# A change to a kernel

A Trainium2 kernel in Tile for eight cores. Each change is traced through the code before it is run; then its result is given, and at the end why.

## The inputs

From the reference program:

~~~python
kernel_name = 'mk_sandwich_d1_jaxref_r4_2397e0'
~~~

The reference program's inputs, by name, type and shape, before any split over the cores:

~~~text
L0_attn_h_t: bfloat16 [4, 2048, 512]
L0_attn_Wc: bfloat16 [512, 128]
L0_attn_bc: bfloat16 [128]
L0_attn_Wcq: bfloat16 [128, 512]
L0_attn_bcq: bfloat16 [512]
L0_attn_Wqr: bfloat16 [128, 256]
L0_attn_bqr: bfloat16 [256]
L0_attn_Wckv: bfloat16 [512, 128]
L0_attn_bckv: bfloat16 [128]
L0_attn_Wck: bfloat16 [128, 512]
L0_attn_bck: bfloat16 [512]
L0_attn_Wkr: bfloat16 [512, 256]
L0_attn_bkr: bfloat16 [256]
L0_attn_Wv: bfloat16 [128, 512]
L0_attn_bv: bfloat16 [512]
L0_attn_Wo: bfloat16 [512, 512]
L0_attn_bo: bfloat16 [512]
L0_ffn_gate_w: bfloat16 [64, 512]
L0_ffn_gate_up_proj: bfloat16 [64, 512, 384]
L0_ffn_down_proj: bfloat16 [64, 192, 512]
L0_ffn_shared_gate_w: bfloat16 [384, 512]
L0_ffn_shared_up_w: bfloat16 [384, 512]
L0_ffn_shared_down_w: bfloat16 [512, 384]
~~~

## The kernel

This version passes the check below.

~~~python
import numpy as np
import ml_dtypes
import concourse.bass as bass
import concourse.tile as tile
from concourse import mybir
BF = mybir.dt.bfloat16
F32 = mybir.dt.float32
I32 = mybir.dt.int32
ALU = mybir.AluOpType
ACTF = mybir.ActivationFunctionType
AX = mybir.AxisListType
GROUPS = [list(range(8))]
BIG = 1e15
SCALER = 1.0 / float(np.sqrt(48.0))
P = 128
NT = 8
EPS = 1e-5
def input_shard_spec():
    c8 = ("core_a", "core_b", "hbm")
    return {
        "L0_ffn_gate_up_proj": (c8, None, None),
        "L0_ffn_down_proj": (c8, None, None),
    }
def _consts():
    bf = ml_dtypes.bfloat16
    c = {}
    c["ident"] = np.eye(128)
    ind = np.zeros((128, 16, 4))
    for X in range(2):
        for r in range(4):
            ind[64 * X + 48 + r, :, r] = 1
    c["ind"] = ind.reshape(128, 64)
    sel = np.zeros((128, 16, 64))
    for h in range(16):
        for d in range(16):
            sel[(h % 6) * 16 + d, h, 32 + d] = 1
        for r in range(4):
            for r2 in range(4):
                if r2 != r:
                    sel[97 + r, h, 48 + r2] = -BIG
    c["sel"] = sel.reshape(128, 1024)
    ax = np.zeros((128, 1024))
    ax[96] = 1
    for r in range(4):
        ax[97 + r] = (np.arange(1024) % 4) == r
    c["ax"] = ax
    e0 = np.zeros((128, 128))
    e0[0] = 1
    c["e0"] = e0
    c["slt"] = np.triu(np.ones((128, 128)), 1)
    c["iota"] = np.tile(np.arange(128.0), (128, 1))
    seg = np.ones((128, 8, 64))
    seg[:, :, 0] = 0
    c["seg"] = seg.reshape(128, 512)
    c["pcol"] = np.arange(128.0).reshape(128, 1)
    names, off, parts = {}, 0, []
    for k, v in c.items():
        names[k] = (off, v.shape[1])
        off += v.shape[1]
        parts.append(v)
    return np.concatenate(parts, 1).astype(bf), names
def kernel(tc, ins, outs):
    nc = tc.nc
    out = outs[0][:, :, :]
    g = {k.replace("L0_attn_", "").replace("L0_ffn_", ""): v[tuple(slice(None) for _ in v.shape)] for k, v in ins.items()}
    x_in = g["h_t"].flatten_outer_dims().rearrange("(p T) f -> p T f", T=64)
    cdata, cn = _consts()
    cdram = nc.inline_tensor(cdata, name="cpack")
    sdata = np.stack([np.arange(128.0), np.arange(128.0) + 1, np.full(128, -0.5), np.full(128, EPS)], 1).astype(np.float32)
    sdram = nc.inline_tensor(sdata, name="cscol")
    v_dram = nc.dram_tensor("v_dram", [1024, 512], BF)
    o_dram = nc.dram_tensor("o_dram", [1024, 512], BF)
    xag = nc.dram_tensor("xag", [8, NT, P, 512], BF)
    part = nc.dram_tensor("part", [64 * P, 512], BF)
    part_rows = part[:, :]
    part4 = part[0:8192, :].rearrange("(r w p) f -> r w p f", r=8, p=P)
    oag = nc.dram_tensor("oag", [8, NT, P, 512], BF)
    from contextlib import ExitStack
    with ExitStack() as st:
        cp = st.enter_context(tc.tile_pool(name="const", bufs=1))
        wp = st.enter_context(tc.tile_pool(name="w", bufs=1))
        bp = st.enter_context(tc.tile_pool(name="big", bufs=1))
        sp = st.enter_context(tc.tile_pool(name="sm", bufs=4))
        tp = st.enter_context(tc.tile_pool(name="tmp", bufs=3))
        ep = st.enter_context(tc.tile_pool(name="exp", bufs=2))
        pst = st.enter_context(tc.tile_pool(name="pst", bufs=1, space=bass.MemoryType.PSUM))
        psm = st.enter_context(tc.tile_pool(name="psm", bufs=2, space=bass.MemoryType.PSUM))
        psb = st.enter_context(tc.tile_pool(name="psb", bufs=2, space=bass.MemoryType.PSUM))
        psg = st.enter_context(tc.tile_pool(name="psg", bufs=1, space=bass.MemoryType.PSUM))
        pid = nc.sync.partition_id()
        x_sb = bp.tile([P, NT, 512], BF, name="x_sb")
        for w in range(0, NT, 2):
            nc.sync.dma_start(out=x_sb[:, w:w + 2, :], in_=x_in[:, bass.ds(pid * 8 + w, 2), :])
        call = cp.tile([P, cdata.shape[1]], BF, name="call")
        nc.scalar.dma_start(out=call[:, 0:128], in_=cdram[:, 0:128])
        scol = cp.tile([P, 4], F32, name="scol")
        nc.scalar.dma_start(out=scol[:], in_=sdram[:, :])
        C = {k: call[:, o:o + n] for k, (o, n) in cn.items()}
        ident = C["ident"]
        def load(name, shape, src, eng=nc.sync):
            t = wp.tile(shape, BF, name=name)
            eng.dma_start(out=t[:], in_=src)
            return t
        Wc = load("Wc", [P, 4, 128], g["Wc"].rearrange("(k p) n -> p k n", p=P), nc.scalar)
        Wckv = load("Wckv", [P, 4, 128], g["Wckv"].rearrange("(k p) n -> p k n", p=P), nc.scalar)
        Wkr = wp.tile([P, 4, 288], BF, name="Wkr")
        nc.gpsimd.memset(Wkr[:, :, 256:288], 0.0)
        nc.scalar.dma_start(out=Wkr[:, :, 0:256], in_=g["Wkr"].rearrange("(k p) n -> p k n", p=P))
        nc.scalar.dma_start(out=call[:, 128:], in_=cdram[:, 128:])
        nc.scalar.preload_act_table_set("natural_log_exp_and_others")
        Wv = load("Wv", [P, 512], g["Wv"][:, :])
        bvb = wp.tile([P, 512], BF, name="bvb")
        nc.gpsimd.memset(bvb[:], 0.0)
        nc.sync.dma_start(out=bvb[0:1, :], in_=g["bv"].rearrange("(o n) -> o n", o=1))
        WQ = wp.tile([P, 16, 64], BF, name="WQ")
        WK = wp.tile([P, 16, 64], BF, name="WK")
        nc.gpsimd.memset(WQ[:, :, 48:64], 0.0)
        nc.gpsimd.memset(WK[:, :, 32:64], 0.0)
        nc.sync.dma_start(out=WQ[:, :, 0:32], in_=g["Wcq"].rearrange("p (h d) -> p h d", h=16))
        nc.sync.dma_start(out=WQ[:, :, 32:48], in_=g["Wqr"].rearrange("p (h d) -> p h d", h=16))
        nc.sync.dma_start(out=WK[:, :, 0:32], in_=g["Wck"].rearrange("p (h d) -> p h d", h=16))
        SelA = C["sel"].rearrange("p (h d) -> p h d", h=16)
        nc.sync.dma_start(out=SelA[96:97, :, 0:32], in_=g["bck"].rearrange("(o h d) -> o h d", o=1, h=16))
        nc.sync.dma_start(out=SelA[96:97, :, 32:48], in_=g["bkr"].rearrange("(o h d) -> o h d", o=1, h=16))
        qb = wp.tile([P, 16], BF, name="qb")
        nc.gpsimd.memset(qb[:], 0.0)
        bcol = wp.tile([P, 2], BF, name="bcol")
        with nc.allow_non_contiguous_dma(reason="bias columns"):
            nc.sync.dma_start(out=bcol[:, 0:1], in_=g["bc"].rearrange("(p o) -> p o", o=1))
            nc.sync.dma_start(out=bcol[:, 1:2], in_=g["bckv"].rearrange("(p o) -> p o", o=1))
            for X in range(2):
                nc.sync.dma_start(out=qb[64 * X:64 * X + 32, :], in_=g["bcq"].rearrange("(h d) -> d h", h=16))
                nc.sync.dma_start(out=qb[64 * X + 32:64 * X + 48, :], in_=g["bqr"].rearrange("(h d) -> d h", h=16))
        Wo = load("Wo", [P, 4, 512], g["Wo"].rearrange("(k p) n -> p k n", p=P))
        bos = wp.tile([1, 512], BF, name="bos")
        nc.sync.dma_start(out=bos[:], in_=g["bo"].rearrange("(o n) -> o n", o=1))
        gw = load("gw", [64, 512], g["gate_w"][:, :])
        sgu = bp.tile([P, 6, 512], BF, name="sgu")
        nc.sync.dma_start(out=sgu[:, 0:3, :], in_=g["shared_gate_w"].rearrange("(c p) n -> p c n", p=P))
        nc.sync.dma_start(out=sgu[:, 3:6, :], in_=g["shared_up_w"].rearrange("(c p) n -> p c n", p=P))
        sdw = bp.tile([P, 4, 384], BF, name="sdw")
        nc.sync.dma_start(out=sdw[:], in_=g["shared_down_w"].rearrange("(c p) n -> p c n", p=P))
        zt = bp.tile([P, 512], BF, name="zt")
        nc.gpsimd.memset(zt[:], 0.0)
        def transpose4(dst, src, n=4, rows=P, eng=None):
            pt = pst.tile([P, 4, 128], BF, name="pt")
            for j in range(n):
                nc.tensor.transpose(pt[:, j, 0:rows], src[0:rows, j * 128:(j + 1) * 128], ident[0:rows, 0:rows])
            (eng or nc.vector.tensor_copy)(dst, pt[:, 0:n, 0:rows])
        def act_copy(o, i):
            nc.scalar.activation(o, i, ACTF.Copy)
        def rstd_of(src, mv, rs):
            st6 = sp.tile([P, 6], F32, name="st6")
            nc.vector.bn_stats(st6[:], src)
            nc.vector.bn_aggr(mv, st6[:])
            ve = sp.tile([P, 1], F32, name="ve")
            nc.vector.tensor_scalar(ve[:], mv[:, 1:2], EPS, None, ALU.add)
            nc.gpsimd.tensor_tensor(rs, ve[:], scol[:, 2:3], ALU.pow)
        def act_rstd(rs, var, scale):
            nc.scalar.activation(rs, var, ACTF.Ln, bias=scol[:, 3:4], scale=scale)
            nc.scalar.activation(rs, rs, ACTF.Exp, scale=-0.5)
        xnT = bp.tile([P, 4, 1024], BF, name="xnT", tag="s6")
        mvs = [None] * NT
        rss = [None] * NT
        for w in range(NT + 1):
            if w < NT:
                mvs[w] = sp.tile([P, 2], F32, name="mv")
                rss[w] = sp.tile([P, 1], F32, name="rs")
                st6 = sp.tile([P, 6], F32, name="st6")
                nc.vector.bn_stats(st6[:], x_sb[:, w, :])
                nc.vector.bn_aggr(mvs[w][:], st6[:])
                act_rstd(rss[w][:], mvs[w][:, 1:2], 1.0)
            if w:
                v = w - 1
                xn = tp.tile([P, 512], BF, name="xn", tag="xn")
                nc.vector.tensor_scalar(xn[:], x_sb[:, v, :], mvs[v][:, 0:1], rss[v][:], ALU.subtract, ALU.mult)
                transpose4(xnT[:, :, v * P:(v + 1) * P], xn[:], eng=act_copy if v % 2 else None)
        bcf = wp.tile([P, 2], F32, name="bcf")
        nc.vector.tensor_copy(bcf[:], bcol[:])
        QB = wp.tile([P, 16, 4], BF, name="QB")
        nc.vector.tensor_tensor(QB[:], C["ind"].rearrange("p (h r) -> p h r", h=16), qb[:].unsqueeze(2).to_broadcast([P, 16, 4]), ALU.add)
        cqT = bp.tile([P, 1024], BF, name="cqT")
        ckvT = bp.tile([P, 1024], BF, name="ckvT")
        krT = bp.tile([P, 3, 1024], BF, name="krT")
        nc.gpsimd.tensor_copy(krT[96:128, :, :], C["ax"][96:128, :].unsqueeze(1).to_broadcast([32, 3, 1024]))
        def latent(hh, which):
            sl = slice(hh * 512, hh * 512 + 512)
            pm = psm.tile([P, 512], F32, name="pm")
            if which < 2:
                W, M, c0 = (Wckv, Wc)[which], 128, 0
            else:
                W, M, c0 = Wkr, 96, 96 * (which - 2)
            for k in range(4):
                nc.tensor.matmul(pm[0:M, :], W[:, k, c0:c0 + M], xnT[:, k, sl], start=(k == 0), stop=(k == 3))
            if which == 0:
                nc.scalar.activation(ckvT[:, sl], pm[:], ACTF.Identity, bias=bcf[:, 1:2])
            elif which == 1:
                nc.scalar.activation(cqT[:, sl], pm[:], ACTF.Identity, bias=bcf[:, 0:1])
            else:
                nc.vector.tensor_copy(krT[0:96, which - 2, sl], pm[0:96, :])
        V2 = bp.tile([P, 128, 33], BF, name="V2", tag="s5")
        nc.gpsimd.memset(V2[:, :, 32:33], 1.0)
        vsrc = v_dram[:, :].rearrange("(g t) (j d) -> (t j) g d", t=8, j=16)
        for hh in range(2):
            latent(hh, 0)
            for w in range(4 * hh, 4 * hh + 4):
                pm = psm.tile([P, 512], F32, name="pm")
                nc.tensor.matmul(pm[:], ckvT[:, w * P:(w + 1) * P], Wv[:], start=True, stop=False)
                nc.tensor.matmul(pm[:], C["e0"], bvb[:], start=False, stop=True)
                vt = tp.tile([P, 512], BF, name="vt", tag="oT")
                (nc.vector.tensor_copy if w % 2 else act_copy)(vt[:], pm[:])
                nc.sync.dma_start(out=v_dram[w * P:(w + 1) * P, :], in_=vt[:])
            nc.sync.dma_start(out=V2[:, hh * 64:hh * 64 + 64, 0:32], in_=vsrc[:, hh * 64:hh * 64 + 64, :])
        for which in range(1, 5):
            for hh in range(2):
                latent(hh, which)
        GU = wp.tile([P, 8, 4, 384], BF, name="GU")
        DN = wp.tile([96, 8, 2, 512], BF, name="DN")
        for e in range(0, 8, 2):
            nc.sync.dma_start(out=GU[:, e:e + 2, :, :], in_=g["gate_up_proj"][e:e + 2].rearrange("e (k p) n -> p e k n", p=P))
            nc.sync.dma_start(out=DN[:, e:e + 2, :, :], in_=g["down_proj"][e:e + 2].rearrange("e (k p) n -> p e k n", p=96))
        pz = part[:, :].rearrange("(c p j) f -> c p j f", p=P, j=16)
        for c in range(pz.shape[0]):
            nc.sync.dma_start(out=pz[c], in_=zt[:].unsqueeze(1).to_broadcast([P, 16, 512]))
        qT = bp.tile([P, 512, 16], BF, name="qT", tag="s1")
        kT = bp.tile([P, 512, 16], BF, name="kT", tag="s2")
        for h2 in range(8):
            pq = psb.tile([P, 2, 512], F32, name="pb")
            for i in range(2):
                h = h2 * 2 + i
                for X in range(2):
                    nc.tensor.matmul(pq[64 * X:64 * X + 64, i, :], WQ[:, h, :], cqT[:, X * 512:X * 512 + 512], start=True, stop=True)
            nc.vector.tensor_tensor(qT[:, :, 2 * h2:2 * h2 + 2].rearrange("p (a r) h -> p h a r", r=4),
                                    pq[:].rearrange("p h (a r) -> p h a r", r=4),
                                    QB[:, 2 * h2:2 * h2 + 2, :].unsqueeze(2).to_broadcast([P, 2, 128, 4]), ALU.add)
            pk = psb.tile([P, 2, 512], F32, name="pb")
            for i in range(2):
                h = h2 * 2 + i
                for X in range(2):
                    o = pk[64 * X:64 * X + 64, i, :]
                    nc.tensor.matmul(o, WK[:, h, :], ckvT[:, X * 512:X * 512 + 512], start=True, stop=False)
                for X in range(2):
                    o = pk[64 * X:64 * X + 64, i, :]
                    nc.tensor.matmul(o, SelA[:, h, :], krT[:, h // 6, X * 512:X * 512 + 512], start=False, stop=True)
            act_copy(kT[:, :, 2 * h2:2 * h2 + 2].rearrange("p t h -> p h t"), pk[:])
        qf = qT[:].rearrange("p t h -> p (t h)")
        kf = kT[:].rearrange("p t h -> p (t h)")
        Pt = bp.tile([P, 2, 64, 64], BF, name="Pt", tag="s3")
        O_sb = bp.tile([P, 2, 2, 32, 32], BF, name="O_sb", tag="s4")
        units = [(0, 0), (0, 1), (1, 0), (1, 1)]
        mxs, mTs = [], []
        for n in range(4):
            mx = bp.tile([P, 64], BF, name=f"mx{n}")
            nc.gpsimd.memset(mx[:], 0.0)
            mxs.append(mx)
            mTs.append(bp.tile([P, 128], BF, name=f"mT{n}"))
        def s_part(n):
            X, u = units[n]
            rows = slice(64 * X, 64 * X + 64)
            for gb in (2 * u, 2 * u + 1):
                pscr = psb.tile([P, 2, 8, 64], F32, name="pb")
                for gi in range(16):
                    gg = gb * 16 + gi
                    for h in range(2):
                        b = (2 * gg + h) * 64
                        nc.tensor.matmul(pscr[64 * h:64 * h + 64, gi // 8, gi % 8, :], qf[rows, b:b + 64], kf[rows, b:b + 64], start=True, stop=True)
                nc.vector.tensor_reduce(mxs[n][:, gb * 16:gb * 16 + 16], pscr[:].rearrange("p a b c -> p (a b) c"), AX.X, ALU.max, negate=True)
        def sT_part(n):
            X, u = units[n]
            rows = slice(64 * X, 64 * X + 64)
            mT = mTs[n]
            pt = pst.tile([P, 4, 128], BF, name="pt")
            nc.tensor.transpose(pt[rows, 0, :], mxs[n][:], ident)
            nc.vector.tensor_copy(mT[rows, :], pt[rows, 0, :])
            for gb in (2 * u, 2 * u + 1):
                pscr = psb.tile([P, 2, 8, 64], F32, name="pb")
                for gi in range(16):
                    gg = gb * 16 + gi
                    col = 64 * X + gg
                    for h in range(2):
                        b = (2 * gg + h) * 64
                        nc.tensor.matmul(pscr[64 * h:64 * h + 64, gi // 8, gi % 8, :], kf[rows, b:b + 64], qf[rows, b:b + 64], start=True, stop=False)
                    for h in range(2):
                        nc.tensor.matmul(pscr[64 * h:64 * h + 64, gi // 8, gi % 8, :], ident[rows, col:col + 1].to_broadcast([64, 64]), mT[rows, 64 * h:64 * h + 64], start=False, stop=True)
                nc.scalar.activation(Pt[:, X, gb * 16:gb * 16 + 16, :], pscr[:].rearrange("p a b c -> p (a b) c"), ACTF.Exp, scale=SCALER)
        osink = o_dram[:, :].rearrange("(x gg gp h t) (i d) -> x gp (t i) h gg d", x=2, gg=32, gp=2, h=2, i=16)
        def av_part(n):
            X, u = units[n]
            for g0 in (32 * u, 32 * u + 16):
                pos = psb.tile([P, 2, 512], F32, name="pb")
                for gi in range(16):
                    gg = g0 + gi
                    for h in range(2):
                        rr = slice(64 * h, 64 * h + 64)
                        oo = 64 * (gi % 2)
                        c0 = (gi // 2) * 33
                        nc.tensor.matmul(pos[oo:oo + 64, h, c0:c0 + 33], Pt[rr, X, gg, :], V2[rr, X * 64 + gg, :], start=True, stop=True)
                pv = pos[:, :, 0:264].rearrange("p h (a b) -> p h a b", b=33)
                rc = sp.tile([P, 2, 8, 1], F32, name="rc")
                nc.vector.reciprocal(rc[:], pv[:, :, :, 32:33])
                nc.vector.tensor_tensor(O_sb[:, X, :, g0 // 2:g0 // 2 + 8, :], pv[:, :, :, 0:32], rc[:].to_broadcast([P, 2, 8, 32]), ALU.mult)
            if True:
                for gp in range(2):
                  for h in range(2):
                    nc.sync.dma_start(out=osink[X, gp, :, h, 16 * u:16 * u + 16, :], in_=O_sb[64 * gp:64 * gp + 64, X, h, 16 * u:16 * u + 16, :])
        s_part(0)
        s_part(1)
        sT_part(0)
        s_part(2)
        sT_part(1)
        av_part(0)
        s_part(3)
        sT_part(2)
        av_part(1)
        sT_part(3)
        av_part(2)
        av_part(3)
        gwT = wp.tile([P, 4, 64], BF, name="gwT")
        transpose4(gwT[:], gw[:], rows=64, eng=act_copy)
        wom = wp.tile([P, 4], F32, name="wom")
        nc.vector.tensor_reduce(wom[:], Wo[:], AX.X, ALU.add)
        nc.vector.tensor_scalar(wom[:], wom[:], 1.0 / 512, None, ALU.mult)
        for k in range(4):
            nc.vector.tensor_scalar(Wo[:, k, :], Wo[:, k, :], wom[:, k:k + 1], None, ALU.subtract)
        bom = wp.tile([1, 1], F32, name="bom")
        nc.vector.tensor_reduce(bom[:], bos[:], AX.X, ALU.add)
        nc.vector.tensor_scalar(bom[:], bom[:], 1.0 / 512, None, ALU.mult)
        bob = wp.tile([P, 512], BF, name="bob")
        nc.gpsimd.memset(bob[:], 0.0)
        nc.vector.tensor_scalar(bob[0:1, :], bos[:], bom[:], None, ALU.subtract)
        x12 = bp.tile([P, 2, NT, 512], BF, name="x12", tag="s1")
        x1, x2 = x12[:, 0, :, :], x12[:, 1, :, :]
        x2T = bp.tile([P, 4, 1024], BF, name="x2T", tag="s6")
        Wsel = bp.tile([P, 8, NT, 8], BF, name="Wsel")
        sd = {}
        def st_a(w):
            om = tp.tile([P, 512], BF, name="om", tag="xn")
            nc.sync.dma_start(out=om[:], in_=o_dram[w * P:(w + 1) * P, :])
            oT = tp.tile([P, 4, 128], BF, name="oT", tag="oT")
            transpose4(oT[:], om[:])
            pm = psm.tile([P, 512], F32, name="pm")
            for k in range(4):
                nc.tensor.matmul(pm[:], oT[:, k, :], Wo[:, k, :], start=(k == 0), stop=False)
            nc.tensor.matmul(pm[:], C["e0"], bob[:], start=False, stop=True)
            ss = sp.tile([P, 1], F32, name="ss")
            jk = tp.tile([P, 512], BF, name="jk", tag="yn")
            nc.scalar.activation(jk[:], pm[:], ACTF.Square, accum_out=ss[:])
            rs = sp.tile([P, 1], F32, name="rsa")
            act_rstd(rs[:], ss[:], 1.0 / 512)
            sd[w] = (pm, rs)
        def st_b1(w):
            pm, rs = sd[w]
            nc.vector.scalar_tensor_tensor(x1[:, w, :], pm[:], rs[:], x_sb[:, w, :], ALU.mult, ALU.add)
            st6 = sp.tile([P, 6], F32, name="st6")
            nc.vector.bn_stats(st6[:], x1[:, w, :])
            mv = sp.tile([P, 2], F32, name="mv")
            nc.vector.bn_aggr(mv[:], st6[:])
            rs = sp.tile([P, 1], F32, name="rsb")
            act_rstd(rs[:], mv[:, 1:2], 1.0)
            sd[w] = (mv, rs)
        def st_b2(w):
            mv, rs = sd[w]
            nc.vector.tensor_scalar(x2[:, w, :], x1[:, w, :], mv[:, 0:1], rs[:], ALU.subtract, ALU.mult)
        def st_c(w):
            transpose4(x2T[:, :, w * P:(w + 1) * P], x2[:, w, :], eng=act_copy)
            pl = psg.tile([P, 64], F32, name="pl")
            for k in range(4):
                nc.tensor.matmul(pl[:], x2T[:, k, w * P:(w + 1) * P], gwT[:, k, :], start=(k == 0), stop=(k == 3))
            t8 = sp.tile([P, 8], F32, name="t8")
            nc.vector.max(t8[:], pl[:])
            nm = sp.tile([P, 1], F32, name="nm")
            nc.vector.tensor_scalar(nm[:], t8[:, 0:1], -1.0, None, ALU.mult)
            ex = sp.tile([P, 64], F32, name="ex")
            sm = sp.tile([P, 1], F32, name="smm")
            nc.scalar.activation(ex[:], pl[:], ACTF.Exp, bias=nm[:], accum_out=sm[:])
            sd[w] = (pl, t8, ex, sm)
        def st_d(w):
            pl, t8, ex, sm = sd[w]
            ri = sp.tile([P, 1], F32, name="ri")
            nc.vector.reciprocal(ri[:], sm[:])
            exn = sp.tile([P, 64], F32, name="exn")
            nc.vector.tensor_scalar(exn[:], ex[:], ri[:], 1e-30, ALU.mult, ALU.max)
            nc.vector.scalar_tensor_tensor(Wsel[:, :, w, :], pl[:].rearrange("p (a b) -> p a b", a=8), t8[:, 5:6],
                                           exn[:].rearrange("p (a b) -> p a b", a=8), ALU.is_ge, ALU.mult)
        for i in range(NT + 3):
            if i < NT:
                st_a(i)
            if 0 <= i - 1 < NT:
                st_b1(i - 1)
            if 0 <= i - 3 < NT:
                st_d(i - 3)
            if 0 <= i - 2 < NT:
                st_c(i - 2)
            if 0 <= i - 1 < NT:
                st_b2(i - 1)
        sguT = wp.tile([P, 4, 768], BF, name="sguT")
        for c in range(6):
            transpose4(sguT[:, :, c * 128:(c + 1) * 128], sgu[:, c, :], eng=act_copy)
        sdT = wp.tile([P, 3, 512], BF, name="sdT")
        for c in range(4):
            transpose4(sdT[:, :, c * 128:(c + 1) * 128], sdw[:, c, :], n=3, eng=act_copy)
        hsT = bp.tile([P, 3, 1024], BF, name="hsT", tag="s4")
        def shared_up(hh):
            sl = slice(hh * 512, hh * 512 + 512)
            for c in range(3):
                pgu = psb.tile([P, 2, 512], F32, name="pb")
                for u in range(2):
                    for k in range(4):
                        nc.tensor.matmul(pgu[:, u, :], sguT[:, k, (u * 3 + c) * 128:(u * 3 + c) * 128 + 128], x2T[:, k, sl], start=(k == 0), stop=(k == 3))
                sgs = tp.tile([P, 512], BF, name="sgs")
                nc.scalar.activation(sgs[:], pgu[:, 0, :], ACTF.Silu)
                nc.vector.tensor_tensor(hsT[:, c, sl], pgu[:, 1, :], sgs[:], ALU.mult)
        Wr = bp.tile([P, 8, 64], BF, name="Wr")
        with tc.collective(replica_groups=GROUPS, shared_outs=[xag[:, :, :, :], Wr[:]], sems=2) as cc:
            tot = 0
            for w in range(NT):
                tot += cc.remote_dma_broadcast_einops(xag[:, w, :, :], x2[:, w, :], remote_sem=cc.sems[0], repeat="R p f -> S R p f", exact_deps=True)
            n2 = cc.remote_dma_broadcast_einops(Wr[:], Wsel[:].rearrange("p s w e -> p s (w e)"), remote_sem=cc.sems[1], rearrange="R p S f -> S p R f")
            shared_up(0)
            cc.wait_inc(cc.sems[1], n2, acquire=[Wr[:]])
            cc.wait_inc(cc.sems[0], tot, acquire=[xag[:, :, :, :]])
        Rm = bp.tile([P, 8, 128], BF, name="Rm")
        Mc = bp.tile([P, 8, 64], BF, name="Mc")
        cl = bp.tile([P, 8, 64], BF, name="cl")
        nc.vector.tensor_copy(Rm[:, :, 64:128], Wr[:].rearrange("p r (w e) -> p e (r w)", w=8).rearrange("p e (r w) -> p e r w", r=8))
        nc.vector.tensor_scalar(Mc[:], Rm[:, :, 64:128], 0.0, None, ALU.is_gt)
        nc.vector.tensor_tensor_scan(cl[:].rearrange("p e t -> p (e t)"), C["seg"], Mc[:].rearrange("p e t -> p (e t)"), 0.0, ALU.mult, ALU.add)
        pp = psm.tile([P, 512], F32, name="pm")
        tot8 = bp.tile([P, 8], BF, name="tot8")
        nc.vector.tensor_copy(tot8[:], cl[:, :, 63])
        nc.tensor.matmul(pp[:, 0:8], C["slt"], tot8[:], start=True, stop=True)
        cprev = bp.tile([P, 8], F32, name="cprev")
        cend = bp.tile([P, 8], F32, name="cend")
        nc.vector.tensor_copy(cprev[:], pp[:, 0:8])
        nc.vector.tensor_tensor(cend[:], cprev[:], tot8[:], ALU.add)
        pr = psb.tile([P, 8, 128], F32, name="pb")
        pbase = psm.tile([P, 512], F32, name="pm")
        for e in range(8):
            lt = sp.tile([P, 128], BF, name="lt")
            nc.vector.tensor_scalar(lt[:], C["iota"], cend[:, e:e + 1], None, ALU.is_lt)
            oh = sp.tile([P, 128], BF, name="oh")
            nc.vector.scalar_tensor_tensor(oh[:], C["iota"], cprev[:, e:e + 1], lt[:], ALU.is_ge, ALU.mult)
            nc.vector.tensor_scalar(Rm[:, e, 0:64], cl[:, e, :], cprev[:, e:e + 1], 200.0, ALU.add, ALU.min)
            nc.tensor.matmul(pr[:, e, :], oh[:], Rm[:, e, :], start=True, stop=True)
            nc.tensor.matmul(pbase[:, e:e + 1], oh[:], C["pcol"], start=True, stop=True)
        loc = bp.tile([P, 8], F32, name="loc")
        wgt = bp.tile([P, 8], F32, name="wgt")
        idx = bp.tile([P, 8], I32, name="idx")
        cnt = bp.tile([P, 8, 64], BF, name="cnt")
        nc.vector.tensor_scalar(cnt[:], pr[:, :, 0:64], scol[:, 0:1], None, ALU.is_le)
        nc.vector.tensor_reduce(loc[:], cnt[:], AX.X, ALU.add)
        nc.vector.scalar_tensor_tensor(idx[:], loc[:], 128.0, pbase[:, 0:8], ALU.mult, ALU.add)
        Xe = bp.tile([P, 2, 8, 512], BF, name="Xe", tag="s2")
        Xg, eo = Xe[:, 0, :, :], Xe[:, 1, :, :]
        nc.gpsimd.memset(Xg, 0.0)
        xag_rows = xag[:, :, :, :].rearrange("r w p f -> (r w p) f")
        for e in range(8):
            nc.gpsimd.indirect_dma_start(out=Xg[:, e, :], out_offset=None, in_=xag_rows,
                                         in_offset=bass.IndirectOffsetOnAxis(ap=idx[:, e:e + 1], axis=0),
                                         bounds_check=8191, oob_is_err=False)
        wv = bp.tile([P, 8, 64], BF, name="wv")
        ce = bp.tile([P, 8, 64], BF, name="ce")
        nc.vector.tensor_scalar(ce[:], pr[:, :, 0:64], scol[:, 1:2], None, ALU.is_equal)
        nc.vector.tensor_tensor(wv[:], pr[:, :, 64:128], ce[:], ALU.mult)
        nc.vector.tensor_reduce(wgt[:], wv[:], AX.X, ALU.add)
        shared_up(1)
        for e in range(8):
            XT = ep.tile([P, 4, 128], BF, name="XT")
            transpose4(XT[:], Xg[:, e, :])
            ph = psm.tile([P, 4, 128], F32, name="pm")
            for c in range(4):
                for k in range(4):
                    nc.tensor.matmul(ph[0:96, c, :], GU[:, e, k, c * 96:c * 96 + 96], XT[:, k, :], start=(k == 0), stop=(k == 3))
            sg = ep.tile([96, 2, 128], BF, name="sg")
            nc.scalar.activation(sg[:], ph[0:96, 0:2, :], ACTF.Silu)
            hd = ep.tile([96, 2, 128], BF, name="hd")
            nc.vector.tensor_tensor(hd[:], ph[0:96, 2:4, :], sg[:], ALU.mult)
            pd = psm.tile([P, 512], F32, name="pm")
            for k in range(2):
                nc.tensor.matmul(pd[:], hd[:, k, :], DN[:, e, k, :], start=(k == 0), stop=(k == 1))
            nc.vector.tensor_scalar(eo[:, e, :], pd[:], wgt[:, e:e + 1], None, ALU.mult)
            nc.gpsimd.indirect_dma_start(out=part_rows, out_offset=bass.IndirectOffsetOnAxis(ap=idx[:, e:e + 1], axis=0),
                                         in_=eo[:, e, :], in_offset=None, compute_op=ALU.add, bounds_check=8191, oob_is_err=False)
        rxo = bp.tile([P, 2, NT, 512], BF, name="rxo", tag="s3")
        rt, xo = rxo[:, 0, :, :], rxo[:, 1, :, :]
        with tc.collective(replica_groups=GROUPS, shared_outs=[rt], shared_ins=[part_rows], sems=1) as cc:
            tot = 0
            for w in range(NT):
                tot += cc.remote_dma_broadcast_einops(rt[:, w, :], part4[:, w, :, :], remote_sem=cc.sems[0], reduce="R S p f -> S p f", op=ALU.add)
            cc.wait_inc(cc.sems[0], tot, acquire=[rt], acquire_for_writing=[part_rows])
        for w in range(NT):
            pm = psm.tile([P, 512], F32, name="pm")
            for c in range(3):
                nc.tensor.matmul(pm[:], hsT[:, c, w * P:(w + 1) * P], sdT[:, c, :], start=(c == 0), stop=False)
            nc.tensor.matmul(pm[:], ident, rt[:, w, :], start=False, stop=True)
            mv = sp.tile([P, 2], F32, name="mv")
            rs = sp.tile([P, 1], F32, name="rs")
            rstd_of(pm[:], mv[:], rs[:])
            yn = tp.tile([P, 512], BF, name="yn", tag="yn")
            nc.vector.tensor_scalar(yn[:], pm[:], mv[:, 0:1], rs[:], ALU.subtract, ALU.mult)
            nc.vector.tensor_tensor(xo[:, w, :], yn[:], x1[:, w, :], ALU.add)
        outf = out.flatten_outer_dims().rearrange("(p r w) f -> p r w f", p=P, r=8)
        with tc.collective(replica_groups=GROUPS, shared_outs=[oag[:, :, :, :]], sems=NT) as cc:
            incs = [cc.remote_dma_broadcast_einops(oag[:, w, :, :], xo[:, w, :], remote_sem=cc.sems[w], repeat="R p f -> S R p f", exact_deps=True) for w in range(NT)]
            for w in range(NT):
                cc.wait_inc(cc.sems[w], incs[w], acquire=[oag[:, w, :, :]])
        for w in range(NT):
            nc.sync.dma_start(out=outf[:, :, w, :], in_=oag[:, w, :, :].rearrange("r p f -> p r f"))
~~~

## The check

Each version is built for the chip and then run in the instruction-level simulator with its race detector on. The run must end, and the outputs must be finite and agree with the reference within bounds. A version can fail by a data race, a semaphore race, a deadlock, NaN or inf, wrong values, a read of memory that it has not written, or a refusal by the build. The simulator fills memory that was never written with NaN and refuses most reads of bytes that still belong to an earlier tile. Tile gives a tile its slot at its first write; tiles of one tag take their slots in the order in which the code first writes them, while other ready work may be reordered; a deadlock over slots is found when the kernel is built.

## Change 1, to the kernel above

~~~diff
--- before.py
+++ after.py
@@ -3,6 +3,7 @@
 import concourse.bass as bass
 import concourse.tile as tile
 from concourse import mybir
+from concourse.libnrt import get_dma_mask_from_physical, logical_to_physical_core_id, PhysicalAddress
 BF = mybir.dt.bfloat16
 F32 = mybir.dt.float32
 I32 = mybir.dt.int32
@@ -74,7 +75,6 @@
     part = nc.dram_tensor("part", [64 * P, 512], BF)
     part_rows = part[:, :]
     part4 = part[0:8192, :].rearrange("(r w p) f -> r w p f", r=8, p=P)
-    oag = nc.dram_tensor("oag", [8, NT, P, 512], BF)
     from contextlib import ExitStack
     with ExitStack() as st:
         cp = st.enter_context(tc.tile_pool(name="const", bufs=1))
@@ -88,7 +88,9 @@
         psb = st.enter_context(tc.tile_pool(name="psb", bufs=2, space=bass.MemoryType.PSUM))
         psg = st.enter_context(tc.tile_pool(name="psg", bufs=1, space=bass.MemoryType.PSUM))
         pid = nc.sync.partition_id()
-        x_sb = bp.tile([P, NT, 512], BF, name="x_sb")
+        bufA = bp.tile([P, 2, NT, 512], BF, name="bufA", tag="A")
+        x_sb = bufA[:, 0, :, :]
+        xnT = bufA[:, 1, :, :].rearrange("p (k a) f -> p k (a f)", k=4)
         for w in range(0, NT, 2):
             nc.sync.dma_start(out=x_sb[:, w:w + 2, :], in_=x_in[:, bass.ds(pid * 8 + w, 2), :])
         call = cp.tile([P, cdata.shape[1]], BF, name="call")
@@ -159,7 +161,6 @@
         def act_rstd(rs, var, scale):
             nc.scalar.activation(rs, var, ACTF.Ln, bias=scol[:, 3:4], scale=scale)
             nc.scalar.activation(rs, rs, ACTF.Exp, scale=-0.5)
-        xnT = bp.tile([P, 4, 1024], BF, name="xnT", tag="s6")
         mvs = [None] * NT
         rss = [None] * NT
         for w in range(NT + 1):
@@ -214,11 +215,11 @@
         for which in range(1, 5):
             for hh in range(2):
                 latent(hh, which)
-        GU = wp.tile([P, 8, 4, 384], BF, name="GU")
-        DN = wp.tile([96, 8, 2, 512], BF, name="DN")
+        GU = wp.tile([P, 8, 4, 384], BF, name="GU", tag="GU")
+        DN = wp.tile([P, 8, 2, 512], BF, name="DN", tag="DN")
         for e in range(0, 8, 2):
             nc.sync.dma_start(out=GU[:, e:e + 2, :, :], in_=g["gate_up_proj"][e:e + 2].rearrange("e (k p) n -> p e k n", p=P))
-            nc.sync.dma_start(out=DN[:, e:e + 2, :, :], in_=g["down_proj"][e:e + 2].rearrange("e (k p) n -> p e k n", p=96))
+            nc.sync.dma_start(out=DN[0:96, e:e + 2, :, :], in_=g["down_proj"][e:e + 2].rearrange("e (k p) n -> p e k n", p=96))
         pz = part[:, :].rearrange("(c p j) f -> c p j f", p=P, j=16)
         for c in range(pz.shape[0]):
             nc.sync.dma_start(out=pz[c], in_=zt[:].unsqueeze(1).to_broadcast([P, 16, 512]))
@@ -330,7 +331,7 @@
         nc.vector.tensor_scalar(bob[0:1, :], bos[:], bom[:], None, ALU.subtract)
         x12 = bp.tile([P, 2, NT, 512], BF, name="x12", tag="s1")
         x1, x2 = x12[:, 0, :, :], x12[:, 1, :, :]
-        x2T = bp.tile([P, 4, 1024], BF, name="x2T", tag="s6")
+        x2T = xnT
         Wsel = bp.tile([P, 8, NT, 8], BF, name="Wsel")
         sd = {}
         def st_a(w):
@@ -477,7 +478,7 @@
             nc.vector.tensor_tensor(hd[:], ph[0:96, 2:4, :], sg[:], ALU.mult)
             pd = psm.tile([P, 512], F32, name="pm")
             for k in range(2):
-                nc.tensor.matmul(pd[:], hd[:, k, :], DN[:, e, k, :], start=(k == 0), stop=(k == 1))
+                nc.tensor.matmul(pd[:], hd[:, k, :], DN[0:96, e, k, :], start=(k == 0), stop=(k == 1))
             nc.vector.tensor_scalar(eo[:, e, :], pd[:], wgt[:, e:e + 1], None, ALU.mult)
             nc.gpsimd.indirect_dma_start(out=part_rows, out_offset=bass.IndirectOffsetOnAxis(ap=idx[:, e:e + 1], axis=0),
                                          in_=eo[:, e, :], in_offset=None, compute_op=ALU.add, bounds_check=8191, oob_is_err=False)
@@ -500,9 +501,17 @@
             nc.vector.tensor_scalar(yn[:], pm[:], mv[:, 0:1], rs[:], ALU.subtract, ALU.mult)
             nc.vector.tensor_tensor(xo[:, w, :], yn[:], x1[:, w, :], ALU.add)
         outf = out.flatten_outer_dims().rearrange("(p r w) f -> p r w f", p=P, r=8)
-        with tc.collective(replica_groups=GROUPS, shared_outs=[oag[:, :, :, :]], sems=NT) as cc:
-            incs = [cc.remote_dma_broadcast_einops(oag[:, w, :, :], xo[:, w, :], remote_sem=cc.sems[w], repeat="R p f -> S R p f", exact_deps=True) for w in range(NT)]
-            for w in range(NT):
-                cc.wait_inc(cc.sems[w], incs[w], acquire=[oag[:, w, :, :]])
-        for w in range(NT):
-            nc.sync.dma_start(out=outf[:, :, w, :], in_=oag[:, w, :, :].rearrange("r p f -> p r f"))
+        ga = [bp.tile([P, 8, 2, 512], BF, name="ga0", tag="A"), wp.tile([P, 8, 2, 512], BF, name="ga1", tag="GU"),
+              wp.tile([P, 8, 2, 512], BF, name="ga2", tag="DN"), bp.tile([P, 8, 2, 512], BF, name="ga3", tag="s2")]
+        with tc.collective(replica_groups=GROUPS, shared_outs=[t[:] for t in ga], sems=4) as cc:
+            for arm in tc.SwitchCoreId([mybir.EngineType.Pool, mybir.EngineType.SP], n=128):
+                me = arm.logical % 8
+                dst = logical_to_physical_core_id(arm.logical - me, arm.node_id_4, trn_type="TRN2")
+                full = get_dma_mask_from_physical(int(arm) % 128, dst)
+                pa = PhysicalAddress.from_phys(dst)
+                for j in range(4):
+                    cc.remote_dma(ga[j][:, me, :, :], xo[:, 2 * j:2 * j + 2, :], remote_sem=cc.sems[j], pid=pa.pnc, routing_id=pa.rid, dma_engine_mask=full)
+                if me == 0:
+                    for j in range(4):
+                        cc.wait_inc(cc.sems[j], 8 * bin(full).count("1"), acquire=[ga[j][:]])
+                        nc.sync.dma_start(out=outf[:, :, 2 * j:2 * j + 2, :], in_=ga[j][:])
~~~

### Trace

1. Hunks in order.
 - Import: three routing helpers.
 - `oag` (DRAM) is removed.
 - `x_sb` and `xnT` become the halves of `bufA`, tag "A"; the tag "s6" allocation of `xnT` goes.
 - `GU` and `DN` get explicit tags; `DN` grows from 96 to 128 partitions, and its load and its matmul operand are sliced `0:96`.
 - `x2T = xnT` replaces a second "s6" tile.
 - The last collective becomes four SBUF tiles `ga0..ga3` on tags "A", "GU", "DN", "s2", with four semaphores, a per-core switch, point-to-point sends to one core of the group, and waits plus output DMAs only for `me == 0`.

2. Shapes of the views. `bufA` is [128, 2, 8, 512]. `bufA[:, 1, :, :]` is [128, 8, 512], and "p (k a) f -> p k (a f)" with k=4 gives a=2 and [128, 4, 1024], the old `xnT` shape with contiguous rows. Each half takes 8192 bytes, so "A" takes 16384, equal to the old `x_sb` plus "s6". Partition stays dim 0 in both views, as the Trainium skill's SBUF page requires of engine operands.

3. Does sharing one tile let the `x2T` writes overtake reads of `xnT`? The last `xnT` readers are the matmuls of `latent(hh, which)` up to which=4. The first `x2T` write is `transpose4(x2T[:, :, 0:128], ...)` in `st_c(0)`. Previously a slot handover on "s6" separated them; now it is a write-after-read inside one tile, through the same access view, and Tile derives that dependence from the access history. `st_c(0)` also depends on `x2[:, 0, :]`, which follows the attention computed from `krT`, `cqT` and `ckvT`. The order is doubly held.

4. Does `x_sb` survive to its late read? `st_b1` reads `x_sb[:, w, :]` for w=0..7. Writes to the other half go to bytes 8192..16383, while `x_sb` holds bytes 0..8191. No overlap, so the residual is intact.

5. `DN`. The DMA fills partitions 0..95, and the matmul reads `DN[0:96, e, k, :]` against `hd` with 96 partitions. Partitions 96..127 are never read under this name. The SBUF allocation reserves the bytes on every partition anyway, so per-partition use stays at 8*2*512*2 = 16384.

6. Slot sizes for the reuse. Each `ga` is 8*2*512*2 = 16384 bytes. "A" is 16384, "GU" is 8*4*384*2 = 24576, "DN" is 16384, and "s2" holds `kT` (512*16*2 = 16384) and `Xe` (2*8*512*2 = 16384). No tag grows, and total SBUF is unchanged.

7. Could a slot handover close a cycle? `bufA` is last read by `shared_up(1)`, traced before the expert loop. `GU` and `DN` are last read by the matmuls of e=7. `Xe` is last read by the scatter `in_=eo[:, 7, :]`. All stand in the code before the reduce collective, and none depends on a `ga` tile. Every release can therefore complete before the gather; no cycle.

8. Could a peer write into core 0's slot while it still holds `GU` or `Xe`? The sends target `ga[j][:, me, :, :]` on another core, so local program order does not protect it. The collective declares `shared_outs=[t[:] for t in ga]`, the same declaration that guarded `rt` on tag "s3" after `Pt`. That line makes the receiving buffers part of the entry handshake. Its builder body is not printed.

9. Source and destination of a send. For j=0, `xo[:, 0:2, :]` is [128, 2, 512] and `ga[0][:, me, :, :]` is [128, 2, 512]. For j=3, `xo[:, 6:8, :]` goes to `ga[3]`. Eight senders fill eight disjoint `me` rows. Each `xo` slice is written by the final `tensor_tensor` for w=2j and w=2j+1, a dependence on local tile data.

10. Semaphore totals. Each sender issues one transfer per `cc.sems[j]`; core 0 waits for `8 * bin(full).count("1")`. If `full` has 16 bits, the target is 128, with eight arrivals of 16. Can core 0's own mask have a different population from another sender's? `full` is computed from sender and destination, and the count used is that of core 0 sending to itself. Equal populations give exactly the target; unequal ones would hang or release early. The helper's body is left out, so no inequality is shown. Separate semaphores per j prevent the quarters from filling each other's counts.

11. Removed waits. The old collective waited on eight semaphores on each core before reading `oag`. On seven cores nothing is now read from `ga`, so the missing wait has no consumer there. On core 0 each output DMA follows `cc.wait_inc(..., acquire=[ga[j][:]])`, so the read is behind the full count.

12. Engines in the switch. The arms are opened for Pool and SP; the output DMA is on SP. The engine chosen by `cc.remote_dma` and `cc.wait_inc` is not printed. SP and Pool can both issue DMAs, so nothing shown is illegal.

13. Output mapping. `outf[:, :, 2*j:2*j+2, :]` is [128, 8, 2, 512], axes p, r, w, f. `ga[j][:]` is p, sender, w, f. The input was taken at `pid * 8 + w` inside "(p T)", so T = r*8+w and r must be the sender. `me = arm.logical % 8` supplies r. For j=3, w=6..7 completes the range; all 64 positions are written on core 0. The last DMA dimension is contiguous.

14. What of cores 1..7? They no longer write `out`. If the comparison reads every core's copy, unwritten memory appears there as NaN. The printed check says outputs must agree but does not say which copies are taken. The deciding lines are left out. No on-chip consumer of those copies exists.

15. Weighing. The printed lines show no cycle, no overlapping live bytes, no shape mismatch and no unguarded read. The riskiest new access is the remote write into `ga[j]` over recycled slots, closed by the `shared_outs` declaration and, for the reads, by the `wait_inc` with acquire. Remaining doubts are the unwritten outputs on seven cores and the mask population. The forecast is a pass with those two reserves, the former leading to NaN if it bites.

Verdict before the run: it passes the check (chance of passing: 66 in 100).

### Result

The version deadlocked.

~~~text
concourse.bass_interp.DeadlockException: Deadlock detected!
 Core 0 deadlocked waiting for Sem97 (barrier_Pool_Activation_PE_DVE_SP_release), sem=0 is_ge 1 in instruction I-7043
 Core 0 deadlocked waiting for Sem104 (collective_3_88), sem=96 is_ge 128 in instruction I-7213
~~~

## Trying a fix

Step 10 named this hang. On Sem104 (`collective_3_88`) core 0 waits for 128, eight times the 16 bits of its own `full`, yet only 96 arrive; likely some senders' masks are narrower. The repair sums all eight senders' mask populations where `cc.wait_inc` announces the count, leaving the sends unchanged.

~~~diff
--- before.py
+++ after.py
@@ -513,5 +513,6 @@
                     cc.remote_dma(ga[j][:, me, :, :], xo[:, 2 * j:2 * j + 2, :], remote_sem=cc.sems[j], pid=pa.pnc, routing_id=pa.rid, dma_engine_mask=full)
                 if me == 0:
+                    need = sum(bin(get_dma_mask_from_physical(logical_to_physical_core_id(arm.logical + r, arm.node_id_4, trn_type="TRN2") % 128, dst)).count("1") for r in range(8))
                     for j in range(4):
-                        cc.wait_inc(cc.sems[j], 8 * bin(full).count("1"), acquire=[ga[j][:]])
+                        cc.wait_inc(cc.sems[j], need, acquire=[ga[j][:]])
                         nc.sync.dma_start(out=outf[:, :, 2 * j:2 * j + 2, :], in_=ga[j][:])
~~~

`need` evaluates the mask helper for each sender with the same destination as the send, so it should come to the 96 that arrived, and the output DMAs wait for all eight rows. The four semaphores carry the same total. The risk is that `int(arm) % 128` may differ from the physical number computed for a logical core. The seven cores that write no `out` are a second doubt. Both seem smaller than the evidence for the count. Chance of passing: 82 in 100.

The patched version passed the check.

The run confirms the summed count: the check ends and the outputs agree (it was not run on a chip). It prints neither the eight masks nor how 96 divides among them. The patch cures the fault: reads of `ga[j]` still wait for every arrival, with sends and semaphores unchanged. That the helper gives each sender's number as `int(arm) % 128` was a guess at left-out lines; the pass supports it.

## Why change 1 failed

The target must be the sum of what the senders post. The rule comes from the code and the message, and agrees with the Trainium skill's DMA page: each participating engine posts one increment. Before the change, `incs[w]`, returned by the broadcast itself, was the count handed to `cc.wait_inc`. A chip whose sends used those masks would likely wait in the same way (not run).

The trace in hindsight. Step 10 went wrong at its close. It asked the right question, "Can core 0's own mask have a different population from another sender's?", and then let the equal case stand because the helper's body was left out. The call takes the source as an argument and is evaluated in every arm, so nothing printed makes the eight results equal, and "eight arrivals of 16" was an assumption.

Step 15 then ranked the `ga` writes above this count and listed "the mask population" only as a remaining doubt.

Step 11's conclusion holds, since the read of `ga[j]` is behind the announced count, but its wording makes `wait_inc` the wait. `wait_inc` only declares the count; the DMA's read of `ga[j]` does the waiting. Step 12 likewise looks for the engine of `cc.wait_inc`, which by default holds none.

Step 8 takes the wrong precedent. The broadcast into `rt` has `reduce=`, so each receiver pulls from its peers' `part_rows` and no peer writes `rt`. `Wr` and `xag`, which peers push into, are the declarations that match `ga`.

Step 14's worry, that seven cores leave `out` unwritten, also stands in the patched version, so this check does not fail on it.

To carry over. When broadcasts are replaced by per-core sends with an explicit engine mask, add up the increments each sender will post with its own mask. A target of 8 times the receiver's own mask holds only if the eight masks together have exactly that many bits, as they do when all have the same population.
